# A change to a kernel

A Trainium2 kernel in raw Bass. Each change is traced through the code before it is run; then its result is given, and at the end why.

## The inputs

From the reference program:

~~~python
kernel_name = 'mk_adj_preln_d4_adj_r2_5a9217'
~~~

The reference program's inputs, by name, type and shape:

~~~text
x: float32 [2048, 128]
adj: float32 [2048, 2048]
L0_gnn_weight: float32 [128, 128]
L0_gnn_att_weight: float32 [4, 64]
L2_gnn_W: float32 [3, 128, 128]
L3_gnn_W: float32 [128, 128]
L3_gnn_a: float32 [1, 256]
~~~

## The kernel

This version passes the check below. Parts that the changes do not touch are left out, as marked.

~~~python
import concourse.bass as bass
from concourse import mybir
from contextlib import ExitStack
F32 = mybir.dt.float32
F32R = mybir.dt.float32r
I32 = mybir.dt.int32
BF16 = mybir.dt.bfloat16
ALU = mybir.AluOpType
ACT = mybir.ActivationFunctionType
AX_X = mybir.AxisListType.X
P = 128
N = 2048
T = N // P
D = 128
H = 4
F = D // H
# ... lines 17 to 22 stand in the diff
WC = H * F1 + H
CHUNKS = ((0, 5), (5, 10), (10, 16))
NC = len(CHUNKS)
EPS = 1e-5
# ... lines 27 to 29 left out
def gnn_stack(nc, x, adj, w0, att0, w2, w3, a3, out):
    ctx = ExitStack()
    with ctx:
        def at(name, kb, shape, dt=F32):
            return nc.alloc_sbuf_tensor_at(name, shape, dt, offset=int((kb + LOW) * KB))
        def sem(name):
            return ctx.enter_context(nc.semaphore(name))
        A = at("A", 0, [P, T, N], BF16)
        ATr = at("ATr", 0, [P, T, HALF], F32R)
        AT = at("AT", 64, [P, T, N], BF16)
        X = at("X", 128, [P, T, D])
        WX = at("WX", 136, [P, T, WC])
        WH = WX[:, :, 0:H * F1].rearrange("p t (h f) -> p t h f", f=F1)
        B = 144.5
# ... lines 44 to 48 left out
        h0 = at("h0", B + 52, [P, T, D])
# ... lines 50 to 64 left out
        slots = at("slots", B + 48, [P, T, T])
        G = [at(f"G_{b}", B + 4 * b, [P, T, P], BF16) for b in range(2)]
        zc = [at(f"zc_{b}", B + 8 + 6 * b, [P, NC, H, P]) for b in range(4)]
        wc = [at(f"wc_{b}", B + 32 + 1.75 * b, [P, NC, WC]) for b in range(4)]
        ATc = [at(f"ATc_{b}", B + 39 + 0.75 * b, [P, NC, P], BF16) for b in range(2)]
        mB = [at(f"mB_{b}", [B + 42, B + 52][b], [P, H * P]) for b in range(2)]
        rows = [at(f"rows_{b}", B + 44 + 4 * b, [P, 2, H, P]) for b in range(2)]
        rest0 = at("rest0", B + 52, [P, 4, WC])
        tri = at("tri", B + 54.25, [P, P], BF16)
# ... lines 74 to 90 stand in the diff
        cB3 = at("cB3", 180, [P, N])
        rB3 = at("rB3", 188, [P, N])
        dT = [at(f"dT_{b}", 196 + 2 * b, [P, BANK]) for b in range(2)]
        mx = [at(f"mx_{b}", 200 + 2 * b, [P, BANK]) for b in range(2)]
# ... lines 95 to 103 stand in the diff
        yc = [[at(f"yc_{b}{c}", 152 + 8 * b + 2 * c, [P, BANK]) for c in range(4)] for b in range(2)]
        E01 = at("E01", 168, [P, N])
        Eb = at("Eb", 176, [P, T, P], BF16)
        ATc3 = [at(f"ATc3_{b}", 196 + 1.5 * b, [P, NC, P]) for b in range(2)]
        tc = [at(f"tc_{b}", 199 + 2 * b, [P, BANK]) for b in range(2)]
# ... lines 109 to 117 left out
        ident = const("ident", [P, P])
# ... lines 119 to 132 left out
        W3 = const("W3", [P, D])
        a3B = const("a3B", [P, 2, D])
        W2 = const("W2", [P, 3, D])
        stats = const("stats", [P, T, 6])
        mv = const("mv", [P, T, 2])
        var = const("var", [P, T])
        power = const("power", [P, T])
        rstd = const("rstd", [P, T])
# ... lines 141 to 153 left out
        c3 = const("c3", [P, T])
        c3s = const("c3s", [P, T])
        r3 = const("r3", [P, T])
        inv = const("inv", [P, T])
        deg = const("deg", [P, T])
        bank = [ctx.enter_context(nc.psum_tensor(f"bank{i}", [P, BANK], F32)) for i in range(8)]
# ... lines 160 to 165 left out
        vec = sem("vec")
        h_ready = sem("h_ready")
        var_ready = sem("var_ready")
        rstd_ready = sem("rstd_ready")
        hT_banks = sem("hT_banks")
        hT_ready = sem("hT_ready")
        w2T_banks = sem("w2T_banks")
        w2_ready = sem("w2_ready")
        proj_banks = sem("proj_banks")
        proj_ready = sem("proj_ready")
# ... lines 176 to 208 left out
        g3_used = sem("g3_used")
        rc_seq = sem("rc_seq")
        e3_copied = sem("e3_copied")
# ... lines 212 to 214 left out
        num3_bank = sem("num3_bank")
        ln_ready = sem("ln_ready")
        y_ready = sem("y_ready")
        t_ready = sem("t_ready")
# ... lines 219 to 222 left out
        att3_ready = sem("att3_ready")
        att3_used = sem("att3_used")
        un3_kept = sem("un3_kept")
# ... lines 226 to 233 left out
        oT_ready = sem("oT_ready")
        o_turned = sem("o_turned")
        o_kept = sem("o_kept")
# ... lines 237 to 242 stand in the diff
        z_ready = sem("z_ready")
        den_ready = sem("den_ready")
        lo_ready = sem("lo_ready")
# ... lines 246 to 259 left out
        dmax = sem("dmax")
        x_final = sem("x_final")
        passed = sem("passed")
# ... lines 263 to 269 stand in the diff
        def choose(engine, layer, by_slots, over_all):
            first = layer == 0
            engine.wait_ge(choice, 2 if first else 3)
            flag = engine.alloc_register(f"dense_{layer}_" + str(engine.engine).split(".")[-1])
# ... lines 274 to 300 left out
        def steps(engine, lead, follow, turn=None):
            lead(0, 0, 0)
            for half in range(2):
# ... lines 304 to 314 left out
                follow(s0 + T - 1, T - 1, 1, half)
        block = ctx.enter_context(nc.Block())
        @block.sync
        def _(sp):
            sp.dma_start(X[:, :, :], x.rearrange("(t p) f -> p t f", p=P)).then_inc(x_loaded, 16)
            def load(it, b):
                sp.dma_start(a32[b][:, :], adj[bass.ds(it * P, P), :]).then_inc(a_loaded[b], 16)
            load(0, 0)
            load(1, 1)
            with sp.Fori(1, HT) as g:
# ... lines 325 to 333 stand in the diff
                pool.sem_inc(free, count)
            nc.gpsimd.memset(ones[:, :], 1.0).then_inc(const_ready, 1)
            nc.gpsimd.memset(zeros[:, :], 0.0).then_inc(const_ready, 1)
            nc.gpsimd.memset(power[:, :], -0.5).then_inc(const_ready, 1)
# ... lines 338 to 340 left out
            nc.gpsimd.affine_select(out=ident[:, :], in_=ones[:, :], compare_op=ALU.is_equal, fill=0.0, base=0,
                                    pattern=[[-1, P]], channel_multiplier=1).then_inc(const_ready, 1)
# ... lines 343 to 350 stand in the diff
                if not isinstance(n, int):
                    apart(pool)
                nc.gpsimd.tensor_tensor(dst[:, :].rearrange("p (t q) -> p t q", q=P),
                                        ident[:, :].unsqueeze(1).to_broadcast([P, 4, P]),
                                        col.unsqueeze(2).to_broadcast([P, 4, P]), ALU.mult).then_inc(diag_ready, 1)
            rstd_of(0)
            pool.wait_ge(logits_ready, 1)
            nc.gpsimd.affine_select(out=tri[:, :], in_=onesb[:, :], compare_op=ALU.is_ge, fill=0.0, base=0,
                                    pattern=[[1, P]], channel_multiplier=-1).then_inc(pieces0_ready, 1)
            count = 1
            for q in range(4):
                ts = slice(4 * q, 4 * q + 4)
# ... lines 363 to 374 left out
            def over_all():
# ... lines 376 to 379 left out
                with pool.Fori(0, 2) as g:
                    for e in range(2):
                        h = 2 * g + e
                        pool.wait_ge(oT_ready, 4 * g + 2 * e + 2)
                        nc.gpsimd.tensor_copy(whc[e][:, :, :], WH[:, :, bass.ds(h, 1), :].rearrange("p t o f -> p t (o f)")).then_inc(cur_ready, 1)
                        nc.gpsimd.tensor_copy(cc[e][:, :], c1col[:, bass.ds(h, 1), :].rearrange("p o t -> p (o t)")).then_inc(cur_ready, 1)
                        nc.gpsimd.tensor_copy(cc2[e][:, :], c2col[:, bass.ds(h, 1), :].rearrange("p o t -> p (o t)")).then_inc(cur_ready, 1)
                        for half in range(2):
                            for k in range(4):
                                col = (pmcol, p2col)[k // 2]
# ... lines 390 to 393 left out
            def row_diagonals(it, b):
                for k, col in enumerate((pcol, mcol)):
# ... lines 396 to 398 left out
                    nc.gpsimd.tensor_tensor(rows[b % 2][:, k, :, :],
                                            ident[:, :].unsqueeze(1).to_broadcast([P, H, P]),
                                            col[:, bass.ds(it, 1), :].rearrange("p o h -> p (o h)").unsqueeze(2)
                                            .to_broadcast([P, H, P]), ALU.mult).then_inc(rows_ready, 1)
# ... lines 403 to 405 left out
            def less_m(it, b):
# ... lines 407 to 409 left out
                nc.gpsimd.tensor_tensor(z, z, mB[b % 2][:, :].unsqueeze(1).to_broadcast([P, NC, H * P]),
                                        ALU.subtract).then_inc(zc_less, 1)
# ... lines 412 to 477 left out
        def _(act):
# ... lines 479 to 485 left out
            def turn_h(dst, use):
                for q in range(4):
                    act.wait_ge(hT_banks, 4 * use + q + 1)
                    nc.scalar.copy(dst[:, q * BANK:(q + 1) * BANK], bank[q][:, :]).then_inc(hT_ready, 1)
            def convert(g, b):
                act.wait_ge(a_loaded[b], 16 * g + 16)
                nc.scalar.copy(A[:, bass.ds(2 * g + b, 1), :].rearrange("p o n -> p (o n)"), a32[b][:, :]).then_inc(a_ready, 1)
# ... lines 493 to 498 left out
            def over_all():
                for n in range(16):
                    act.wait_ge(bc_bank, n + 1)
                    nc.scalar.copy(cB[n // 4][:, (n % 4) * BANK:(n % 4 + 1) * BANK], bank[4 + n % 2][:, :]).then_inc(bc_copied, 1)
                with act.Fori(0, 2) as g:
                    for e in range(2):
                        for half in range(2):
                            u = 4 * g + 2 * e + half
                            for k in range(4):
# ... lines 508 to 510 left out
                                nc.scalar.copy((pmB, p2B)[k // 2][:, lo:lo + BANK], bank[4 + k % 2][:, :]).then_inc(bc_copied, 1)
# ... lines 512 to 521 left out
                            nc.scalar.copy(oT[half][:, BANK:HALF], bank[2 * half + 1][0:F1, :]).then_inc(oT_ready, 1)
            def slot_logits(it, b):
                act.wait_ge(gathered, it + 3)
                act.wait_ge(pc_used, it + 1)
                nc.scalar.copy(wc[b][:, :, :].rearrange("p c w -> p (c w)"), bank[b % 2][:, 0:NC * WC]).then_inc(w_copied, 1)
                act.wait_ge(rows_bank, 2 * it + 6)
                act.wait_ge(zc_less, it + 1)
                nc.scalar.copy(mB[b % 2][:, :], bank[5][:, :]).then_inc(m_copied, 1)
# ... lines 530 to 535 left out
            def copy_output(it):
# ... lines 537 to 539 left out
                nc.scalar.copy(Oc[:, bass.ds(it, 1), :, :].rearrange("p o h f -> p (o h f)"),
# ... lines 541 to 546 left out
                    copy_output(it - 1)
            def by_slots():
                rounds(act, slot_logits, slot_exp)
# ... lines 550 to 572 stand in the diff
            act.wait_ge(bc_copied, 56)
            def over_all3():
                def den_step(s, jt, b):
                    act.wait_ge(num_bank, 2 * s + 2)
                    for q in range(2):
# ... lines 578 to 581 left out
                        nc.scalar.copy(den_hi[b][:, HT * q:HT * q + HT, :], z).then_inc(den_ready, 1)
                def dT_step(s, jt, b, half):
# ... lines 584 to 591 left out
                    nc.scalar.copy(xwc[b][:, :], XW[:, bass.ds(jt, 1), :].rearrange("p o f -> p (o f)")).then_inc(xw_cur, 1)
                steps(act, den_step, dT_step)
                for q in range(4):
                    act.wait_ge(u_bank, q + 1)
                    nc.scalar.copy(uT[:, q * BANK:(q + 1) * BANK], bank[4 + q][:, :]).then_inc(uT_ready, 1)
                for q in range(4):
                    act.wait_ge(u_turned, q + 1)
                    nc.scalar.copy(Un[:, 4 * q:4 * q + 4, :].rearrange("p t f -> p (t f)"), bank[q][:, :]).then_inc(un_ready, 1)
            def exp_er(it, b):
                act.wait_ge(e3_copied, it + 3)
# ... lines 602 to 604 left out
            def exp_u(it, b, c):
                act.wait_ge(e3_copied, it + 3)
                act.wait_ge(num3_bank, 4 * it + 4)
                nc.scalar.activation(denc[b][:, c, :], cB3[:, :], ACT.Exp, bias=rc[b][:, c:c + 1]).then_inc(u3_ready, 1)
            def exp_ln(it, b, c):
                n = 4 * it + c
                act.wait_ge(num3_bank, n + 9)
                act.wait_ge(att3_used, n + 1)
# ... lines 613 to 628 left out
            def by_slots3():
                nc.scalar.preload_act_table_set("natural_log_exp_and_others")
                nc.scalar.activation(E01[:, :], cB3[:, :], ACT.Exp, scale=0.01).then_inc(e01_ready, 1)
                exp_er(0, 0)
                for c in range(NC):
                    exp_u(0, 0, c)
# ... lines 635 to 646 stand in the diff
            def broadcast(dg, n, b):
                pe.wait_ge(diag_ready, n + 1)
                if not isinstance(n, int) or n >= 2:
                    pe.wait_ge(bc_copied, n - 1)
                nc.tensor.matmul(bank[4 + b][:, :], ones[:, :], dg[b][:, :], start=True, stop=True).then_inc(bc_bank, 1)
            pe.wait_ge(const_ready, 7)
            turn_h(h0, 0, 0)
            pe.wait_ge(w_loaded, 80)
            for k in range(3):
                last = nc.tensor.transpose(bank[6][:, P * k:P * k + P], W2[:, k, :], ident[:, :])
            last.then_inc(w2T_banks, 1)
            pe.wait_ge(w2_ready, 1)
            for t in range(T):
                pe.wait_ge(hT_ready, t // 4 + 1)
                last = nc.tensor.matmul(bank[4 + t // 4][:, P * (t % 4):P * (t % 4) + P], hT0[:, P * t:P * t + P],
                                        W0[:, :], start=True, stop=True)
                if t % 4 == 3:
                    last.then_inc(proj_banks, 1)
            pe.wait_ge(proj_ready, 4)
# ... lines 666 to 670 left out
            nc.tensor.matmul(bank[5][0:2 * H, 0:P], ext[:, :], ident[:, :], start=True, stop=True).then_inc(ext_bank, 1)
            pe.wait_ge(ext_ready, 2)
            nc.tensor.matmul(bank[5][:, 0:2 * H], ones[0:2 * H, :], exd[:, :], start=True, stop=True).then_inc(ext_bank, 1)
            pe.wait_ge(hT_ready, 4)
# ... lines 675 to 767 left out
            def by_slots():
                pe.wait_ge(pieces0_ready, 17)
                broadcast_rows(0, 0)
                gather(0, 0)
# ... lines 772 to 807 stand in the diff
            pe.wait_ge(bc_copied, 56)
            pe.wait_ge(over_ready, 2)
            nc.tensor.matmul(bank[7][:, 0:1], ones[:, :], over3[:, :], start=True, stop=True).then_inc(over_bank, 1)
            def over_all3():
                for c in range(4):
                    last = nc.tensor.matmul(bank[4 + c][:, :], zeros[:, :], zeros[:, 0:1].to_broadcast([P, BANK]),
                                            start=True, stop=False)
                def num_step(s, jt, b):
                    pe.wait_ge(lo_ready, 2 * s + 2)
                    pe.wait_ge(num_free, 2 * s + 2)
                    for kt in range(T):
                        if isinstance(s, int) and s % T == 0:
                            pe.wait_ge(atr_ready, s + kt + 1)
# ... lines 821 to 845 left out
            def gather3(it, b):
                pe.wait_ge(g3_ready, it + 1)
                pe.wait_ge(e3_copied, it + 1)
# ... lines 849 to 858 left out
                last.then_inc(g3_used, 1)
            def num3(it, b, c):
                pe.wait_ge(denc_ready, 3 * it + 3)
                pe.wait_ge(t_ready, 4 * it + c + 1)
# ... lines 863 to 867 left out
                last.then_inc(num3_bank, 1)
            def u3(it, b, c):
                pe.wait_ge(att3_ready, 4 * it + c + 9)
                if c == 0:
                    pe.wait_ge(un3_kept, it + 1)
# ... lines 873 to 875 left out
                last.then_inc(att3_used, 1)
# ... lines 877 to 883 left out
            def by_slots3():
                pe.wait_ge(rp_ready, 5)
                gather3(0, 0)
                gather3(1, 1)
                sweep(pe, tile3)
# ... lines 889 to 895 stand in the diff
            def then(instruction):
# ... lines 897 to 931 stand in the diff
            for q in range(4):
                dve.wait_ge(proj_banks, q + 1)
                nc.vector.tensor_copy(WH[:, 4 * q:4 * q + 4, :, 0:F],
                                      bank[4 + q][:, :].rearrange("p (t h f) -> p t h f", t=4, h=H)).then_inc(proj_ready, 1)
            dve.wait_ge(proj_ready, 4)
            pr = h0[:, :, :].rearrange("p t (h f) -> p t h f", h=H)
            for k, col in enumerate((pcol, ccol)):
                then(nc.vector.tensor_tensor(pr, WH[:, :, :, 0:F],
                                             attB[:, :, F * k:F * k + F].unsqueeze(1).to_broadcast([P, T, H, F]), ALU.mult))
# ... lines 941 to 943 left out
            dve.sem_inc(logits_ready, 1)
# ... lines 945 to 948 left out
            nc.vector.tensor_scalar(ext[:, H:2 * H], ext[:, H:2 * H], -1.0, None, ALU.mult).then_inc(ext_ready, 1)
            dve.wait_ge(ext_bank, 1)
            then(nc.vector.tensor_reduce(exm[:, :], bank[5][0:2 * H, 0:P], AX_X, ALU.max))
            nc.vector.tensor_scalar(exd[:, :], ident[0:2 * H, 0:2 * H], exm[:, 0:1], None, ALU.mult).then_inc(ext_ready, 1)
# ... lines 953 to 963 left out
            dve.sem_inc(guard_ready, 1)
# ... lines 965 to 982 left out
            dve.sem_inc(over_ready, 1)
# ... lines 984 to 999 left out
            def over_all():
# ... lines 1001 to 1019 left out
                nc.vector.tensor_tensor(p2col[:, :, :].rearrange("p h t -> p t h"),
                                        p2col[:, :, :].rearrange("p h t -> p t h"), mcol[:, :, :],
                                        ALU.subtract).then_inc(guard_ready, 1)
                dve.wait_ge(at_copied, 2 * T + 4)
                with dve.Fori(0, 2) as g:
                    for e in range(2):
                        for half in range(2):
                            u = 4 * g + 2 * e + half
                            for jt in range(T):
# ... lines 1029 to 1037 left out
                                dve.sem_inc(uv_free, 1)
# ... lines 1039 to 1044 left out
            def one_hot(it, b):
# ... lines 1046 to 1048 left out
                nc.vector.tensor_tensor(G[b % 2][:, :, :], iota[:, :].unsqueeze(1).to_broadcast([P, T, P]),
                                        slotb[:, bass.ds(it, 1), :].rearrange("p o j -> p (o j)").unsqueeze(2)
                                        .to_broadcast([P, T, P]), ALU.is_equal).then_inc(g_ready, 1)
            def edges_and_leaky(it, b):
# ... lines 1053 to 1060 left out
                nc.vector.scalar_tensor_tensor(z, z, 0.2, z, ALU.mult, ALU.max).then_inc(zc_leaky, 1)
# ... lines 1062 to 1072 left out
            before, after = done[0], []
            def counted(part):
                def run():
                    done[0] = before
                    part()
                    after.append(done[0])
                    if done[0] < after[0]:
                        dve.sem_inc(vec, after[0] - done[0])
# ... lines 1081 to 1122 stand in the diff
            then(nc.vector.tensor_tensor(inv[:, :], inv[:, :], deg[:, :], ALU.max))
            then(nc.vector.tensor_reduce(over3[:, :], inv[:, :], AX_X, ALU.max))
            then(nc.vector.tensor_scalar(over3[:, :], over3[:, :], 100.0, None, ALU.is_gt))
            nc.vector.tensor_tensor(over3[:, :], over3[:, :], over[:, :], ALU.max).then_inc(over_ready, 1)
# ... lines 1127 to 1132 stand in the diff
                        nc.vector.scalar_tensor_tensor(zb[q][:, :, :], zb[q][:, :, :], 0.01, zb[q][:, :, :], ALU.mult,
                                                       ALU.max).then_inc(leaky_ready, 1)
                def rec_step(s, jt, b, half):
                    dve.wait_ge(att_free, s + 2)
                    for c in range(2):
# ... lines 1138 to 1142 left out
                        nc.vector.scalar_tensor_tensor(dT[c][:, :], bank[2 * b + c][:, :], 0.0, dT[c][:, :],
                                                       ALU.not_equal, ALU.mult).then_inc(num_free, 1)
                        dve.wait_ge(rec_seq, 2 * s + c + 1)
                        dve.wait_ge(num_free, 2 * s + c + 5)
                        nc.vector.reciprocal(mx[c][:, :], mx[c][:, :]).then_inc(rec_ready, 1)
# ... lines 1148 to 1152 left out
            def one_hot3(it, b):
                dve.wait_ge(g3_used, it + 1)
                if not isinstance(it, int):
                    apart(dve)
                nc.vector.tensor_tensor(G3[b][:, :, :], iota[:, :].unsqueeze(1).to_broadcast([P, T, P]),
                                        slotb[:, bass.ds(it, 1), :].rearrange("p o j -> p (o j)").unsqueeze(2)
                                        .to_broadcast([P, T, P]), ALU.is_equal).then_inc(g3_ready, 1)
            def edges3(it, b):
                dve.wait_ge(g3_used, it + 3)
                dve.wait_ge(num3_bank, 4 * it + 4)
                nc.vector.tensor_copy(ATc3[b][:, :, :].rearrange("p c i -> p (c i)"), bank[4 + b][:, 0:NC * P])
                pieces = bank[4 + b][:, NC * P:NC * P + 3 * NC].rearrange("p (c k) -> p c k", k=3)
# ... lines 1165 to 1167 left out
                nc.vector.tensor_copy(r_of, pieces[:, :, 2:3]).then_inc(rc_seq, 1)
                dve.wait_ge(rc_seq, 3 * it + 1)
                nc.vector.tensor_tensor(r_of, r_of, pieces[:, :, 1:2], ALU.add).then_inc(rc_seq, 1)
                dve.wait_ge(rc_seq, 3 * it + 2)
                nc.vector.tensor_tensor(r_of, r_of, pieces[:, :, 0:1], ALU.add).then_inc(rc_seq, 1)
                dve.wait_ge(rc_seq, 3 * it + 3)
                dve.sem_inc(e3_copied, 1)
            def den3(it, b, c):
                dve.wait_ge(er_ready, it + 1)
                dve.wait_ge(u3_ready, 3 * it + c + 1)
                nc.vector.scalar_tensor_tensor(denc[b][:, c, :], E01[:, :], er[b][:, c:c + 1], denc[b][:, c, :],
                                               ALU.mult, ALU.max).then_inc(denc_ready, 1)
            def newton3(it, b, c):
# ... lines 1181 to 1184 left out
                nc.vector.tensor_tensor(tc[c % 2][:, :], bank[c][:, :], yc[b][c][:, :], ALU.mult).then_inc(t_ready, 1)
                dve.wait_ge(t_ready, n + 5)
                nc.vector.scalar_tensor_tensor(yc[b][c][:, :], tc[c % 2][:, :], 2.0, yc[b][c][:, :], ALU.subtract,
                                               ALU.mult).then_inc(s_ready, 1)
            def leaky3(it, b):
                dve.wait_ge(z3_ready, it + 1)
                z = dTc[b][:, :, :].rearrange("p j i -> p (j i)")
                nc.vector.scalar_tensor_tensor(z, z, 0.01, z, ALU.mult, ALU.max).then_inc(z3_leaky, 1)
            def keep3(it, b):
                dve.wait_ge(att3_used, 4 * it + 12)
                if not isinstance(it, int):
                    apart(dve)
                nc.vector.tensor_tensor(Un[:, bass.ds(it, 1), :].rearrange("p o f -> p (o f)"), bank[6 + b][:, 0:D],
                                        mk[:, bass.ds(it, 1)].to_broadcast([P, D]), ALU.mult).then_inc(un3_kept, 1)
# ... lines 1199 to 1212 left out
            def by_slots3():
                nc.vector.tensor_copy(rp[:, :, 0:1], r3[:, :].unsqueeze(2)).then_inc(rp_ready, 1)
                nc.vector.memset(Eb[:, :, :], 0.0).then_inc(rp_ready, 1)
                dve.wait_ge(rp_ready, 2)
                nc.vector.tensor_tensor(r3[:, :].unsqueeze(2), r3[:, :].unsqueeze(2), rp[:, :, 0:1],
                                        ALU.subtract).then_inc(rp_ready, 1)
                dve.wait_ge(rp_ready, 3)
                nc.vector.tensor_copy(rp[:, :, 1:2], r3[:, :].unsqueeze(2)).then_inc(rp_ready, 1)
                nc.vector.tensor_scalar(Eb[:, :, P - 1:P], mk[:, :].unsqueeze(2), 1.0, None, ALU.add)
                dve.wait_ge(rp_ready, 4)
                nc.vector.tensor_tensor(rp[:, :, 2:3], r3[:, :].unsqueeze(2), rp[:, :, 1:2],
                                        ALU.subtract).then_inc(rp_ready, 1)
# ... lines 1225 to 1229 left out
                    den3(0, 0, c)
                leaky3(0, 0)
                sweep(dve, tile3)
# ... lines 1233 to 1243 stand in the diff
    import concourse.bacc as bacc
    from concourse import mybir as mb
    from concourse.bass_utils import run_bass_kernel_spmd
# ... lines 1247 to 1256 left out
~~~

## The check

Each version is built for the chip and then run in the instruction-level simulator with its race detector on. The run must end, and the outputs must be finite and agree with the reference within bounds. A version can fail by a data race, a semaphore race, a deadlock, NaN or inf, wrong values, a read of memory that it has not written, or a refusal by the build. The simulator fills memory that was never written with NaN and refuses most reads of bytes that still belong to an earlier tile.

## Change 1, to the kernel above

~~~diff
--- before.py
+++ after.py
@@ -17,6 +17,8 @@
 F1 = F + 1
 HALF = N // 2
 HT = T // 2
+GT = 4
+NG = T // GT
 BANK = 512
 PW = 3 * D + 2
 PC = 3 * D + 1
@@ -74,17 +76,19 @@
         some = at("some", B + 54.75, [P, T, T], BF16)
         whp = at("whp", B + 55.25, [P, T, 3, WC], BF16)
         Os = at("Os", B + 29, [P, T, H, F1])
-        acc = at("acc", B + 15, [P, T, PC])
-        pcs = at("pcs", B + 39.5, [P, T, PW], BF16)
+        accs = [at(f"accs_{b}", B + 15.5 + 6.03125 * b, [P, GT, PC]) for b in range(2)]
+        pcs2 = at("pcs2", B + 27.75, [P, T, PW], BF16)
+        pcs = at("pcs", B + 39.875, [P, T, PW], BF16)
         h1 = at("h1", B + 52, [P, T, D])
-        s1 = at("s1", B + 60, [P, T, D])
-        hT2 = at("hT2", B + 60, [P, N])
         ys = at("ys", 136, [P, T, 3 * D])
+        sg = at("sg", B + 60, [P, GT, D])
+        rest = at("rest", B + 62, [P, GT, D])
+        hTs = [at(f"hTs_{b}", B + 64 + 2 * b, [P, BANK]) for b in range(2)]
+        sg3 = at("sg3", B + 27.75, [P, GT, D])
+        hTs3 = [at(f"hTs3_{b}", B + 29.75 + 2 * b, [P, BANK]) for b in range(2)]
+        pr3 = at("pr3", B + 33.75, [P, GT, D])
         den_hi = [at(f"den_hi_{b}", 136 + 8 * b, [P, T, P], F32R) for b in range(2)]
         den_lo = [at(f"den_lo_{b}", 152 + 8 * b, [P, T, P], F32R) for b in range(2)]
-        h3 = at("h3", 152, [P, T, D])
-        hT3 = at("hT3", 160, [P, N])
-        pr3 = at("pr3", 136, [P, T, D])
         zb = [at(f"zb_{b}", 168 + 4 * b, [P, HT, P]) for b in range(2)]
         dv = [at(f"dv_{b}", 176 + 2 * b, [P, BANK]) for b in range(2)]
         diag3 = [at(f"diag3_{b}", 168 + 2 * b, [P, BANK]) for b in range(2)]
@@ -95,9 +99,10 @@
         XW = at("XW", 204, [P, T, D])
         uT = at("uT", 136, [P, N])
         Un = at("Un", 144, [P, T, D])
-        acc3 = at("acc3", 152, [P, T, PC])
+        accs3 = [at(f"accs3_{b}", 152 + 6.03125 * b, [P, GT, PC]) for b in range(2)]
         pcs3 = at("pcs3", 176.5, [P, T, PW], BF16)
-        s3 = [at("s3_0", 189, [P, T, D]), at("s3_1", 197, [P, T, D])]
+        s3 = at("s3", 189, [P, GT, D])
+        rest3 = at("rest3", 191, [P, GT, D])
         denc = [at(f"denc_{b}", 24 * b, [P, NC, N]) for b in range(2)]
         dTc = [at(f"dTc_{b}", 48 + 8 * b, [P, T, P]) for b in range(2)]
         G3 = [at(f"G3_{b}", 136 + 4 * b, [P, T, P], BF16) for b in range(2)]
@@ -237,6 +242,7 @@
         pieces_ready = sem("pieces_ready")
         mm_bank = sem("mm_bank")
         mm_copied = sem("mm_copied")
+        acc_used = sem("acc_used")
         atr_ready = sem("atr_ready")
         half_done = sem("half_done")
         xw_cur = sem("xw_cur")
@@ -263,7 +269,7 @@
         stored = sem("stored")
         CREDIT = {uv_free: 2, p_free: 2, oT_ready: 4, o_turned: 2, o_kept: 2, at_copied: 4, mm_copied: 2,
                   some_ready: 2, gathered: 2, w_copied: 2, e_copied: 2, rows_bank: 4, zc_less: 2, pc_ready: 4,
-                  g3_used: 2, e3_copied: 2, num3_bank: 8, t_ready: 4, att3_ready: 8, att3_used: 8, un3_kept: 2,
+                  g3_used: 2, e3_copied: 2, num3_bank: 8, acc_used: 2, t_ready: 4, att3_ready: 8, att3_used: 8, un3_kept: 2,
                   pc_used: 4, zc_ready: 2, num_bank: 4, num_free: 4, att_ready: 2, att_free: 2}
         def apart(engine):
             engine.sem_inc(passed, 1)
@@ -325,9 +331,12 @@
                 for b in range(2):
                     sp.wait_ge(a_ready, 2 * g + b - 1)
                     load(2 * g + b, b)
-            sp.wait_ge(x_final, 1)
-            sp.dma_start(out.rearrange("(t p) f -> p t f", p=P), X[:, :, :]).then_inc(stored, 16)
-            sp.wait_ge(stored, 16)
+            outT = out.rearrange("(t p) f -> p t f", p=P)
+            for q in range(NG):
+                ts = slice(GT * q, GT * q + GT)
+                sp.wait_ge(x_final, q + 1)
+                sp.dma_start(outT[:, ts, :], X[:, ts, :]).then_inc(stored, 16)
+            sp.wait_ge(stored, 16 * NG)
         @block.gpsimd
         def _(pool):
             for free, count in CREDIT.items():
@@ -343,8 +352,10 @@
             pool.wait_ge(const_ready, 6)
             nc.gpsimd.tensor_copy(identb[:, :], ident[:, :]).then_inc(const_ready, 1)
             def rstd_of(layer):
-                pool.wait_ge(var_ready, layer + 1)
-                nc.gpsimd.tensor_tensor(rstd[:, :], var[:, :], power[:, :], ALU.pow).then_inc(rstd_ready, 1)
+                for q in range(NG):
+                    ts = slice(GT * q, GT * q + GT)
+                    pool.wait_ge(var_ready, NG * layer + q + 1)
+                    nc.gpsimd.tensor_tensor(rstd[:, ts], var[:, ts], power[:, ts], ALU.pow).then_inc(rstd_ready, 1)
             def diagonal(dst, col, n):
                 if not isinstance(n, int) or n >= 2:
                     pool.wait_ge(bc_bank, n - 1)
@@ -550,23 +561,39 @@
                 copy_output(T - 1)
                 act.sem_inc(bc_copied, 48)
             choose(act, 0, by_slots, over_all)
-            def products(dst, base):
-                with act.Fori(0, HT) as g:
-                    for b in range(2):
-                        act.wait_ge(mm_bank, base + 2 * g + b + 1)
-                        nc.scalar.copy(dst[:, bass.ds(2 * g + b, 1), :].rearrange("p o n -> p (o n)"),
-                                       bank[b][:, 0:PC]).then_inc(mm_copied, 1)
-            products(acc, 0)
-            turn_h(hT2, 1)
-            for t in range(T):
-                act.wait_ge(proj_banks, 4 + t + 1)
-                nc.scalar.copy(ys[:, t, :], bank[4 + t % 4][:, 0:3 * D]).then_inc(proj_ready, 1)
-            products(acc, T)
-            products(acc, 2 * T)
-            turn_h(hT3, 2)
-            for q in range(4):
+            def products(dst, number, columns, turned=None, projected=None):
+                for q in range(NG):
+                    act.wait_ge(acc_used, NG * number + q + 1)
+                    with act.Fori(0, GT // 2) as g:
+                        for b in range(2):
+                            act.wait_ge(mm_bank, T * number + GT * q + 2 * g + b + 1)
+                            nc.scalar.copy(dst[q % 2][:, bass.ds(2 * g + b, 1), 0:columns].rearrange("p o n -> p (o n)"),
+                                           bank[b][:, 0:columns]).then_inc(mm_copied, 1)
+                    if turned is not None and q >= 1:
+                        turned(q - 1)
+                    if turned is not None and q >= 2:
+                        projected(q - 2)
+                if turned is not None:
+                    projected(NG - 2)
+                    turned(NG - 1)
+                    projected(NG - 1)
+            def turned_group(dst, use):
+                def run(q):
+                    act.wait_ge(hT_banks, 4 * use + q + 1)
+                    if q >= 2:
+                        act.wait_ge(proj_banks, (4 + GT * (q - 1)) if use == 1 else (4 + T + q - 1))
+                    nc.scalar.copy(dst[q % 2][:, :], bank[2 + q % 2][:, :]).then_inc(hT_ready, 1)
+                return run
+            def projected2(q):
+                for t in range(GT * q, GT * q + GT):
+                    act.wait_ge(proj_banks, 4 + t + 1)
+                    nc.scalar.copy(ys[:, t, :], bank[4 + t % 4][:, 0:3 * D]).then_inc(proj_ready, 1)
+            def projected3(q):
                 act.wait_ge(proj_banks, 4 + T + q + 1)
-                nc.scalar.copy(XW[:, 4 * q:4 * q + 4, :].rearrange("p t f -> p (t f)"), bank[4 + q][:, :]).then_inc(proj_ready, 1)
+                nc.scalar.copy(XW[:, GT * q:GT * q + GT, :].rearrange("p t f -> p (t f)"), bank[4 + q][:, :]).then_inc(proj_ready, 1)
+            products(accs, 0, PC, turned_group(hTs, 1), projected2)
+            products(accs, 1, 3 * D)
+            products(accs, 2, 3 * D, turned_group(hTs3, 2), projected3)
             for k in range(8):
                 act.wait_ge(bc_bank, 48 + k + 1)
                 nc.scalar.copy((cB3, rB3)[k // 4][:, (k % 4) * BANK:(k % 4 + 1) * BANK], bank[4 + k % 2][:, :]).then_inc(bc_copied, 1)
@@ -635,12 +662,12 @@
                 exp_dT(0, 0)
                 sweep(act, tile3)
             choose(act, 3, by_slots3, over_all3)
-            products(acc3, 3 * T)
+            products(accs3, 3, 3 * D)
         @block.tensor
         def _(pe):
             def turn_h(src, layer, use):
-                pe.wait_ge(h_ready, layer + 1)
                 for t in range(T):
+                    pe.wait_ge(h_ready, NG * layer + t // GT + 1)
                     last = nc.tensor.transpose(bank[t // 4][:, P * (t % 4):P * (t % 4) + P], src[:, t, :], ident[:, :])
                     if t % 4 == 3:
                         last.then_inc(hT_banks, 1)
@@ -772,36 +799,52 @@
                 rounds(pe, prepare, slot_output)
                 pe.sem_inc(bc_bank, 48)
             choose(pe, 0, by_slots, over_all)
-            def product(adjacency, pieces, number):
-                pe.wait_ge(pieces_ready, number + 1)
-                base = T * number
-                with pe.Fori(0, HT) as g:
-                    for b in range(2):
-                        i = 2 * g + b
-                        pe.wait_ge(mm_copied, base + i + 1)
-                        for kt in range(T):
-                            last = nc.tensor.matmul(bank[b][:, 0:PC], adjacency[:, kt, bass.ds(i * P, P)],
-                                                    pieces[:, kt, 0:PC], start=kt == 0, stop=kt == T - 1)
-                        last.then_inc(mm_bank, 1)
-            product(A, pcs, 0)
-            pe.wait_ge(mm_copied, T + 2)
-            turn_h(h1, 2, 1)
-            for t in range(T):
-                pe.wait_ge(hT_ready, 4 + t // 4 + 1)
-                if t >= 4:
-                    pe.wait_ge(proj_ready, 4 + t - 3)
-                nc.tensor.matmul(bank[4 + t % 4][:, 0:3 * D], hT2[:, P * t:P * t + P],
-                                 W2[:, :, :].rearrange("p k o -> p (k o)"), start=True, stop=True).then_inc(proj_banks, 1)
-            product(AT, pcs, 1)
-            product(AT, pcs, 2)
-            pe.wait_ge(mm_copied, 3 * T + 2)
-            turn_h(h3, 3, 2)
-            for t in range(T):
-                pe.wait_ge(hT_ready, 8 + t // 4 + 1)
-                last = nc.tensor.matmul(bank[4 + t // 4][:, P * (t % 4):P * (t % 4) + P], hT3[:, P * t:P * t + P],
-                                        W3[:, :], start=True, stop=True)
-                if t % 4 == 3:
-                    last.then_inc(proj_banks, 1)
+            def product(adjacency, pieces, number, columns, turn=None, project=None):
+                pe.wait_ge(pieces_ready, NG * number + NG)
+                for q in range(NG):
+                    with pe.Fori(0, GT // 2) as g:
+                        for b in range(2):
+                            pe.wait_ge(mm_copied, T * number + GT * q + 2 * g + b + 1)
+                            for kt in range(T):
+                                last = nc.tensor.matmul(bank[b][:, 0:columns],
+                                                        adjacency[:, kt, bass.ds((GT * q + 2 * g + b) * P, P)],
+                                                        pieces[:, kt, 0:columns], start=kt == 0, stop=kt == T - 1)
+                            last.then_inc(mm_bank, 1)
+                    if turn is not None and q >= 1:
+                        turn(q - 1)
+                    if turn is not None and q >= 2:
+                        project(q - 2)
+                if turn is not None:
+                    project(NG - 2)
+                    turn(NG - 1)
+                    project(NG - 1)
+            def turn_group(layer, use):
+                def run(q):
+                    pe.wait_ge(h_ready, NG * layer + q + 1)
+                    if q >= 2:
+                        pe.wait_ge(hT_ready, 4 * use + q - 1)
+                    for k in range(GT):
+                        last = nc.tensor.transpose(bank[2 + q % 2][:, P * k:P * k + P], h1[:, GT * q + k, :], ident[:, :])
+                    last.then_inc(hT_banks, 1)
+                return run
+            def project2(q):
+                pe.wait_ge(hT_ready, 4 + q + 1)
+                for t in range(GT * q, GT * q + GT):
+                    if t >= 4:
+                        pe.wait_ge(proj_ready, 4 + t - 3)
+                    k = t % GT
+                    nc.tensor.matmul(bank[4 + t % 4][:, 0:3 * D], hTs[q % 2][:, P * k:P * k + P],
+                                     W2[:, :, :].rearrange("p k o -> p (k o)"), start=True, stop=True).then_inc(proj_banks, 1)
+            def project3(q):
+                pe.wait_ge(hT_ready, 8 + q + 1)
+                for k in range(GT):
+                    last = nc.tensor.matmul(bank[4 + q][:, P * k:P * k + P], hTs3[q % 2][:, P * k:P * k + P],
+                                            W3[:, :], start=True, stop=True)
+                last.then_inc(proj_banks, 1)
+            product(A, pcs, 0, PC, turn_group(2, 1), project2)
+            product(AT, pcs2, 1, 3 * D)
+            pe.wait_ge(proj_ready, 4 + T)
+            product(AT, pcs, 2, 3 * D, turn_group(3, 2), project3)
             pe.wait_ge(proj_ready, 8 + T)
             for k in range(8):
                 broadcast(diag3, 48 + k, k % 2)
@@ -889,7 +932,7 @@
                 for c in range(4):
                     u3(T - 1, 1, c)
             choose(pe, 3, by_slots3, over_all3)
-            product(AT, pcs3, 3)
+            product(AT, pcs3, 3, 3 * D)
         @block.vector
         def _(dve):
             done = [0]
@@ -897,35 +940,42 @@
                 done[0] += 1
                 instruction.then_inc(vec, 1)
                 dve.wait_ge(vec, done[0])
-            def layernorm(layer, dst):
-                for t in range(T):
+            def group(q):
+                return slice(GT * q, GT * q + GT)
+            def moments(q):
+                for t in range(GT * q, GT * q + GT):
                     last = nc.vector.bn_stats(stats[:, t, :], X[:, t, :])
                 then(last)
-                for t in range(T):
+                for t in range(GT * q, GT * q + GT):
                     last = nc.vector.bn_aggr(mv[:, t, :], stats[:, t, :])
                 then(last)
-                nc.vector.tensor_scalar(var[:, :], mv[:, :, 1:2].rearrange("p t o -> p (t o)"), EPS, None,
+                nc.vector.tensor_scalar(var[:, group(q)], mv[:, group(q), 1:2].rearrange("p t o -> p (t o)"), EPS, None,
                                         ALU.add).then_inc(var_ready, 1)
-                dve.wait_ge(rstd_ready, layer + 1)
-                for t in range(T):
+            def normal(layer, q, dst):
+                dve.wait_ge(rstd_ready, NG * layer + q + 1)
+                for t in range(GT * q, GT * q + GT):
                     last = nc.vector.tensor_scalar(dst[:, t, :], X[:, t, :], mv[:, t, 0:1], rstd[:, t:t + 1],
                                                    ALU.subtract, ALU.mult)
                 then(last)
-                done[0] += 1
-                nc.vector.tensor_scalar(dst[:, :, :], dst[:, :, :], 0.0, None, ALU.max).then_inc(vec, 1)
-                dve.wait_ge(vec, done[0])
+                then(nc.vector.tensor_scalar(dst[:, group(q), :], dst[:, group(q), :], 0.0, None, ALU.max))
                 dve.sem_inc(h_ready, 1)
-            def split(src, dst, rest):
-                then(nc.vector.tensor_copy(dst[:, :, 0:D], src))
-                then(nc.vector.tensor_tensor(rest[:, :, :], src, dst[:, :, 0:D], ALU.subtract))
-                then(nc.vector.tensor_copy(dst[:, :, D:2 * D], rest[:, :, :]))
-                nc.vector.tensor_tensor(dst[:, :, 2 * D:3 * D], rest[:, :, :], dst[:, :, D:2 * D],
-                                        ALU.subtract).then_inc(pieces_ready, 1)
-            def join(src, dst):
-                then(nc.vector.tensor_tensor(dst[:, :, :], src[:, :, 2 * D:3 * D], src[:, :, D:2 * D], ALU.add))
-                then(nc.vector.tensor_tensor(dst[:, :, :], dst[:, :, :], src[:, :, 0:D], ALU.add))
+            def split(src, dst, q, tmp):
+                d = dst[:, group(q), :]
+                then(nc.vector.tensor_copy(d[:, :, 0:D], src))
+                then(nc.vector.tensor_tensor(tmp[:, :, :], src, d[:, :, 0:D], ALU.subtract))
+                then(nc.vector.tensor_copy(d[:, :, D:2 * D], tmp[:, :, :]))
+                then(nc.vector.tensor_tensor(d[:, :, 2 * D:3 * D], tmp[:, :, :], d[:, :, D:2 * D], ALU.subtract))
+                dve.sem_inc(pieces_ready, 1)
+            def join(src, number, q, dst):
+                a = src[q % 2]
+                then(nc.vector.tensor_tensor(dst[:, :, :], a[:, :, 2 * D:3 * D], a[:, :, D:2 * D], ALU.add))
+                then(nc.vector.tensor_tensor(dst[:, :, :], dst[:, :, :], a[:, :, 0:D], ALU.add))
+                dve.sem_inc(acc_used, 1)
             dve.wait_ge(x_loaded, 16)
-            layernorm(0, h0)
+            for q in range(NG):
+                moments(q)
+            for q in range(NG):
+                normal(0, q, h0)
             dve.wait_ge(w2T_banks, 1)
             then(nc.vector.tensor_copy(W2[:, :, :].rearrange("p k o -> p (k o)"), bank[6][:, 0:3 * D]))
             nc.vector.tensor_tensor(W2[:, 0, :], W2[:, 0, :], W2[:, 2, :], ALU.subtract).then_inc(w2_ready, 1)
@@ -1081,42 +1131,61 @@
                     done[0] = after[0]
                 return run
             choose(dve, 0, counted(by_slots), counted(over_all))
-            layernorm(1, h1)
+            for q in range(NG):
+                moments(q)
             then(nc.vector.memset(pcs[:, :, 3 * D:PW], 1.0))
-            split(h1[:, :, :], pcs, s1)
-            dve.wait_ge(mm_copied, T + 2)
-            dg = acc[:, :, 3 * D:PC].rearrange("p t o -> p (t o)")
-            then(nc.vector.tensor_scalar(inv[:, :], dg, 0.0, None, ALU.is_equal))
-            then(nc.vector.tensor_tensor(deg[:, :], dg, inv[:, :], ALU.add))
-            then(nc.vector.reciprocal(deg[:, :], deg[:, :]))
-            then(nc.vector.tensor_scalar(inv[:, :], dg, 0.0, None, ALU.not_equal))
-            then(nc.vector.tensor_tensor(inv[:, :], inv[:, :], deg[:, :], ALU.mult))
-            join(acc, s1)
-            then(nc.vector.tensor_tensor(s1[:, :, :], s1[:, :, :], inv[:, :].unsqueeze(2).to_broadcast([P, T, D]),
-                                         ALU.mult))
-            then(nc.vector.tensor_tensor(X[:, :, :], X[:, :, :], s1[:, :, :], ALU.add))
-            layernorm(2, h1)
-            def narrow(half, tiles):
-                for kt in tiles:
-                    nc.vector.tensor_copy(ATr[:, kt, :], AT[:, kt, HALF * half:HALF * half + HALF]).then_inc(atr_ready, 1)
-            dve.wait_ge(proj_ready, 4 + T)
-            split(ys[:, :, 2 * D:3 * D], pcs, s1)
-            narrow(0, range(T))
-            dve.wait_ge(mm_copied, 2 * T + 2)
-            join(acc, s1)
-            then(nc.vector.scalar_tensor_tensor(s1[:, :, :], s1[:, :, :], 2.0, ys[:, :, D:2 * D], ALU.mult, ALU.add))
-            split(s1[:, :, :], pcs, h1)
-            dve.wait_ge(mm_copied, 3 * T + 2)
-            join(acc, s1)
-            then(nc.vector.tensor_tensor(s1[:, :, :], s1[:, :, :], ys[:, :, 0:D], ALU.add))
-            then(nc.vector.tensor_tensor(X[:, :, :], X[:, :, :], s1[:, :, :], ALU.add))
-            layernorm(3, h3)
-            dve.wait_ge(proj_ready, 8 + T)
-            for k, col in enumerate((c3, r3)):
-                then(nc.vector.tensor_tensor(pr3[:, :, :], XW[:, :, :],
-                                             a3B[:, k:k + 1, :].to_broadcast([P, T, D]), ALU.mult))
-                last = nc.vector.tensor_reduce(col[:, :], pr3[:, :, :], AX_X, ALU.add)
-                then(last)
+            for q in range(NG):
+                normal(1, q, h1)
+                split(h1[:, group(q), :], pcs, q, rest)
+            def layer1(q):
+                dve.wait_ge(mm_copied, GT * q + GT + 2)
+                gq = group(q)
+                dg = accs[q % 2][:, :, 3 * D:PC].rearrange("p t o -> p (t o)")
+                then(nc.vector.tensor_scalar(inv[:, gq], dg, 0.0, None, ALU.is_equal))
+                then(nc.vector.tensor_tensor(deg[:, gq], dg, inv[:, gq], ALU.add))
+                then(nc.vector.reciprocal(deg[:, gq], deg[:, gq]))
+                then(nc.vector.tensor_scalar(inv[:, gq], dg, 0.0, None, ALU.not_equal))
+                then(nc.vector.tensor_tensor(inv[:, gq], inv[:, gq], deg[:, gq], ALU.mult))
+                join(accs, 0, q, sg)
+                then(nc.vector.tensor_tensor(sg[:, :, :], sg[:, :, :], inv[:, gq].unsqueeze(2).to_broadcast([P, GT, D]),
+                                             ALU.mult))
+                then(nc.vector.tensor_tensor(X[:, gq, :], X[:, gq, :], sg[:, :, :], ALU.add))
+                moments(q)
+                normal(2, q, h1)
+            def first_pieces(q):
+                dve.wait_ge(proj_ready, 4 + GT * q + GT)
+                split(ys[:, group(q), 2 * D:3 * D], pcs2, q, rest)
+            for q in range(NG):
+                layer1(q)
+                if q >= 2:
+                    first_pieces(q - 2)
+            for q in range(NG - 2, NG):
+                first_pieces(q)
+            for q in range(NG):
+                dve.wait_ge(mm_copied, T + GT * q + GT + 2)
+                join(accs, 1, q, sg)
+                then(nc.vector.scalar_tensor_tensor(sg[:, :, :], sg[:, :, :], 2.0, ys[:, group(q), D:2 * D], ALU.mult,
+                                                    ALU.add))
+                split(sg[:, :, :], pcs, q, rest)
+            def layer2(q):
+                dve.wait_ge(mm_copied, 2 * T + GT * q + GT + 2)
+                join(accs, 2, q, sg3)
+                then(nc.vector.tensor_tensor(sg3[:, :, :], sg3[:, :, :], ys[:, group(q), 0:D], ALU.add))
+                then(nc.vector.tensor_tensor(X[:, group(q), :], X[:, group(q), :], sg3[:, :, :], ALU.add))
+                moments(q)
+                normal(3, q, h1)
+            def logits3(q):
+                dve.wait_ge(proj_ready, 4 + T + q + 1)
+                for k, col in enumerate((c3, r3)):
+                    then(nc.vector.tensor_tensor(pr3[:, :, :], XW[:, group(q), :],
+                                                 a3B[:, k:k + 1, :].to_broadcast([P, GT, D]), ALU.mult))
+                    then(nc.vector.tensor_reduce(col[:, group(q)], pr3[:, :, :], AX_X, ALU.add))
+            for q in range(NG):
+                layer2(q)
+                if q >= 2:
+                    logits3(q - 2)
+            for q in range(NG - 2, NG):
+                logits3(q)
             nc.vector.tensor_scalar(c3s[:, :], c3[:, :], 0.01, None, ALU.mult).then_inc(logits_ready, 1)
             then(nc.vector.tensor_tensor(inv[:, :], c3[:, :], c3[:, :], ALU.mult))
             then(nc.vector.tensor_tensor(deg[:, :], r3[:, :], r3[:, :], ALU.mult))
@@ -1127,6 +1196,10 @@
             dve.wait_ge(over_bank, 2)
             nc.vector.tensor_scalar(dense3[:, :], bank[7][:, 0:1], 0.0, None, ALU.is_gt).then_inc(choice, 1)
             def over_all3():
+                def narrow(half, tiles):
+                    for kt in tiles:
+                        nc.vector.tensor_copy(ATr[:, kt, :], AT[:, kt, HALF * half:HALF * half + HALF]).then_inc(atr_ready, 1)
+                narrow(0, range(T))
                 def leaky_step(s, jt, b):
                     for q in range(2):
                         dve.wait_ge(z_ready, 2 * s + q + 1)
@@ -1233,11 +1306,13 @@
                 keep3(T - 1, 1)
                 dve.wait_ge(un3_kept, T + 2)
             choose(dve, 3, by_slots3, over_all3)
-            then(nc.vector.memset(pcs3[:, :, 3 * D:PW], 1.0))
-            split(Un[:, :, :], pcs3, s3[0])
-            dve.wait_ge(mm_copied, 4 * T + 2)
-            join(acc3, s3[1])
-            nc.vector.tensor_tensor(X[:, :, :], X[:, :, :], s3[1][:, :, :], ALU.add).then_inc(x_final, 1)
+            for q in range(NG):
+                split(Un[:, group(q), :], pcs3, q, rest3)
+            for q in range(NG):
+                dve.wait_ge(mm_copied, 3 * T + GT * q + GT + 2)
+                join(accs3, 3, q, s3)
+                nc.vector.tensor_tensor(X[:, group(q), :], X[:, group(q), :], s3[:, :, :], ALU.add).then_inc(x_final, 1)
+                dve.wait_ge(x_final, q + 1)
 _INS = ["x", "adj", "L0_gnn_weight", "L0_gnn_att_weight", "L2_gnn_W", "L3_gnn_W", "L3_gnn_a"]
 def kernel(**inputs):
     import numpy as np
~~~

### Trace

1. Hunks in order.
 - Constants: GT = 4, NG = 4.
 - Layout: `accs` (two group buffers), `pcs2`, a moved `pcs`, and `sg`, `rest`, `hTs`, `sg3`, `hTs3`, `pr3`. Full-size `acc`, `s1`, `hT2`, `h3`, `hT3` go.
 - Layer 3 layout: `accs3`, one `s3`, `rest3`.
 - Semaphore `acc_used`, credit 2.
 - SP: output in four DMAs. Pool: `rstd_of` in four groups.
 - ACT: `products` by group, interleaved with `turned_group` (banks 2, 3) and projections (banks 4 to 7).
 - PE: the mirror of that, with `turn_group` reading `h1` for layers 2 and 3.
 - DVE: layernorm split into `moments` and `normal`; `split` and `join` by group; `narrow` moved into `over_all3`; the tail by group.

2. Layer 1 layout, B = 144.5 KB. One `accs` is 4·385·4 = 6160 B, so the pair holds 160 to 166.016 and 166.031 to 172.047. `ys` is 24 KB at 136, ending at 160. `pcs2` is 16·386·2 = 12352 B, 172.25 to 184.3125; `pcs` is 184.375 to 196.4375. `h1` is 8192 B, 196.5 to 204.5; `sg` 204.5 to 206.5; `rest` to 208.5; `hTs` to 212.5. These are mutually disjoint, and the old `hT2` ended at 212.5 too, so the top does not move.

3. PE and ACT in product 0: is there a cycle? PE runs groups 0 and 1, `turn(0)`, group 2, `turn(1)`, `project(0)`, group 3, `turn(2)`, `project(1)`, `project(2)`, `turn(3)`, `project(3)`. ACT copies in the same order. For group 2 ACT needs `acc_used` 3: credit 2 plus the join of `layer1(0)`, which needs `mm_copied` 6, i.e. 2 + 4. `first_pieces(0)` stands before `layer1(3)` and waits for `proj_ready` 8. ACT delivers that in `projected(0)`, before its group 3 copies, so DVE then proceeds to `mm_copied` 18. The order has no cycle.

4. Reuse of the small buffers. `turned(2)` waits for `proj_banks` 4 + 4 = 8, so `project(0)` has read `hTs[0]`; `turned(3)` waits for 12, so `project(1)` has read `hTs[1]`. For use 2 the values are 21 and 22, again `project3(0)` and `project3(1)`. PE reuses bank 2 after `hT_ready` 4·use + 1. `project2` at t = 4 waits for `proj_ready` 5, the copy of tile 0. Before product 2, PE waits for `proj_ready` 20, so banks 4 to 7 are clear for `project3`. Closed.

5. `acc_used` across products: number 1, group 0 waits for 5 = credit 2 + 3 joins, and the third join is the last reader of `accs[0]`. `dg` is read before its own join, with each reader awaited through `then`. Product 3 at q = 3 waits for 16, reached after 14 joins. Closed by `dve.sem_inc(acc_used, 1)` after the second awaited add.

6. Pieces. `pe.wait_ge(pieces_ready, NG * number + NG)` asks for all four groups: 4, 8, 12, 16. Each `split` raises it once after its last awaited write. `pcs` is rewritten for product 2 after DVE has seen `mm_copied` of product 1, so product 0 has finished with it. Products 1 to 3 read 384 columns, so the unwritten ones columns of `pcs2` and `pcs3` are not read. Column 384 is used only in product 0, after the `memset` of `pcs`.

7. `rstd`: pool waits NG·layer + q + 1 and `normal` waits for the same count. Layer 0 does all `moments` first, and later layers are strictly by group. `mv` was awaited by `then` in `moments`. PE's initial `turn_h` waits `h_ready` t//4 + 1. Closed.

8. Layer 2 and 3 temporaries. `sg3`, `hTs3` and `pr3` cover 172.25 to 180.25, over `pcs2`. The first write follows `mm_copied` of product 2, after product 1's reads. `pr3` shares 180 to 180.25 with `cB3`, but `cB3` is filled by broadcasts that follow the logits, after the last `pr3` read. The exact pool lines for `diag3` are left out.

9. XW. `XW = at("XW", 204, [P, T, D])` covers 204 to 212. Its neighbours `sg`, `rest` and `hTs` lie in that range, but their last uses come before product 2: `rest` is last used in the `split` feeding it, and product 2 uses `sg3` and `hTs3`. `h1` covers 196.5 to 204.5, and tile 15 begins at 196.5 + 15·0.5 = 204.0. So `h1[:, 15, :]` and `XW[:, 0, :]` are the same 512 bytes. The old code put layer 3's normalised rows in `h3` at 152, whereas the new `layer2` ends with `normal(3, q, h1)`. Is `h1` tile 15 written after XW tile 0?

10. Order of the two writes. ACT's `projected3(0)` runs at q = 2 of product 2 and writes XW tiles 0 to 3, raising `proj_ready` to 21. On DVE, q = 2 runs `layer2(2)`, then `logits3(0)`, which waits for `4 + T + q + 1` = 21 and reads XW group 0. Only then comes q = 3: `layer2(3)` runs `normal(3, 3, h1)`, writing `dst[:, 15, :]` and applying the max over group 3. XW tile 0 is therefore replaced by normalised, rectified features of tile 15. Nothing copies XW tile 0 again: `projected3(1..3)` write tiles 4 to 15.

11. Is this a race instead? The DVE write follows the XW write through the `proj_ready` wait, and follows its own awaited reads of XW. PE reads `h1` tile 15 after `h_ready` 16. The earlier layer 2 contents of tile 15 were transposed before `proj_ready` 20. Both writes and the known reads are ordered, so the overlap gives finite wrong data.

12. Is the damage used? `c3` and `r3` for group 0 were computed before the clobber and are right. XW itself is the layer 3 value matrix: ACT copies `XW[:, bass.ds(jt, 1), :]` into `xwc` for jt = 0 in the dense branch. In the slot branch the body of `u3` is left out, but it must form the attended sum from the projected features, and XW is their only printed holder. `Un` then reaches X. 128 source nodes carry features that were not multiplied by W3, far outside rounding.

13. Remaining places. `accs3` ends at 164.05, above `Un` (144 to 152); `pcs3` ends near 188.56, `s3` is 189 to 191, `rest3` 191 to 193: disjoint. `narrow` inside `over_all3` writes ATr over A after product 0, the last reader of A. SP waits `x_final` per group and `stored` only at 64, the full sum of four DMAs; the Trainium skill's DMA page warns that an intermediate count does not show which bytes landed, and no intermediate value is used.

14. Forecast: the handshakes close, so the run should end without a race. The certain fault is the 512-byte overlap of `h1` tile 15 with XW tile 0, written in the damaging order on every schedule. The output should be finite and wrong.

Verdict before the run: it gives wrong values (chance of passing: 4 in 100).

### Result

The version read memory that it had not written, or went out of bounds.

~~~text
RuntimeError: Attempt to read data for sbuf tensor XW_139 (id: 96) accessed memory that's potentially conflicting with
  - h1_113 (line 36, 
~~~

## Trying a fix

Steps 9 and 10 found this fault: the tensor read, `XW_139` (id 96), is the `XW` and the conflicting `h1_113` the `h1` they set against each other; the message is cut after "line 36,". Layer 3's rows need a home clear of `XW`; region `A`, idle after product 0, is one.

~~~diff
--- before.py
+++ after.py
@@ -88,4 +88,5 @@
         hTs3 = [at(f"hTs3_{b}", B + 29.75 + 2 * b, [P, BANK]) for b in range(2)]
         pr3 = at("pr3", B + 33.75, [P, GT, D])
+        h3 = at("h3", 0, [P, T, D])
         den_hi = [at(f"den_hi_{b}", 136 + 8 * b, [P, T, P], F32R) for b in range(2)]
         den_lo = [at(f"den_lo_{b}", 152 + 8 * b, [P, T, P], F32R) for b in range(2)]
@@ -819,5 +820,5 @@
                     turn(NG - 1)
                     project(NG - 1)
-            def turn_group(layer, use):
+            def turn_group(src, layer, use):
                 def run(q):
                     pe.wait_ge(h_ready, NG * layer + q + 1)
@@ -825,5 +826,5 @@
                         pe.wait_ge(hT_ready, 4 * use + q - 1)
                     for k in range(GT):
-                        last = nc.tensor.transpose(bank[2 + q % 2][:, P * k:P * k + P], h1[:, GT * q + k, :], ident[:, :])
+                        last = nc.tensor.transpose(bank[2 + q % 2][:, P * k:P * k + P], src[:, GT * q + k, :], ident[:, :])
                     last.then_inc(hT_banks, 1)
                 return run
@@ -842,8 +843,8 @@
                                             W3[:, :], start=True, stop=True)
                 last.then_inc(proj_banks, 1)
-            product(A, pcs, 0, PC, turn_group(2, 1), project2)
+            product(A, pcs, 0, PC, turn_group(h1, 2, 1), project2)
             product(AT, pcs2, 1, 3 * D)
             pe.wait_ge(proj_ready, 4 + T)
-            product(AT, pcs, 2, 3 * D, turn_group(3, 2), project3)
+            product(AT, pcs, 2, 3 * D, turn_group(h3, 3, 2), project3)
             pe.wait_ge(proj_ready, 8 + T)
             for k in range(8):
@@ -1174,5 +1175,5 @@
                 then(nc.vector.tensor_tensor(X[:, group(q), :], X[:, group(q), :], sg3[:, :, :], ALU.add))
                 moments(q)
-                normal(3, q, h1)
+                normal(3, q, h3)
             def logits3(q):
                 dve.wait_ge(proj_ready, 4 + T + q + 1)
~~~

`h3` takes 0 to 8 KB. Its first write follows `mm_copied` of product 2, so product 0 has read `A`; `ATr` and `denc` are written there only after the layer 3 choice, which follows the last transposes. `XW` then has no later writer from `h1`. Risks are a left-out tensor in that region, or another fault hidden behind the first read of `XW`; the handshakes traced so far make both moderate. Chance of passing: 84 in 100.

The patched version passed the check.

The run confirms that the refused read is gone in the simulator; the patched version was not run on a chip. In the layout `h1` tile 15 and `XW` tile 0 still share 512 bytes, but `h1` is no longer written after `XW`. The patch cures the fault, since layer 3's rows no longer enter `XW`'s bytes, and it keeps the whole grouped order. No added semaphore or wait was needed. Starting `XW` at 204.5 would also clear `h1` and end at 212.5, where `hTs` ends, but left-out buffers may lie there; that is untested.

## Why change 1 failed

The check's own text decides the kind of failure: the simulator refuses most reads of bytes that still belong to an earlier tile, and here the read of the clobbered `XW` tile 0 stops the run before values are compared. The first read of `XW`, in `logits3(0)`, comes before the overwrite, and `logits3(1)` to `logits3(3)` read only tiles 4 to 15, so the refused read is likely in the attention branch taken.

Before the change `h1` stood at `B + 52` too. There `layernorm(3, h3)` wrote at 152 KB, and the last use of `h1`, as scratch in `split(s1[:, :, :], pcs, h1)`, preceded the XW copies.

The old code also shows that the data of `A` is no longer needed in product 2: `narrow(0, range(T))` filled 0 to 64 KB before the wait for product 1's results.

A chip would be harmed (not run): by the code's order the layer 3 features of 128 nodes are replaced, and nothing in the printed code would report it.

The trace in hindsight. Steps 9 and 10 reached the cause. The slip is in steps 11 and 14, "the overlap gives finite wrong data" and "The output should be finite and wrong". They assumed that the simulator would carry the clobbered bytes on to the comparison.

The check's own text says otherwise, and `h1` and `XW` are two separately named allocations. Step 12 had even followed the damage to a later read through the name `XW`, `XW[:, bass.ds(jt, 1), :]` at jt = 0. Asking who last wrote those bytes would have given the memory-read verdict.

Step 2 calls its list mutually disjoint, which is true of that list, but it left XW out; step 9 supplied it. Step 9 puts all of `hTs` inside the range of `XW`, but `hTs_1` runs to 212.5 and `XW` ends at 212; this changes nothing in the argument. Step 7 is also wrong, harmlessly, that the layers after layer 0 go strictly by group: layer 1 too runs `moments(q)` for all four groups before its first `normal(1, q, h1)`, and the counts still match.

To carry over. When a change gives an old buffer a new, later use, compare its byte range with every fixed-offset buffer live at that time. Where the later read goes through another tensor's name, expect this simulator to refuse most such reads before it compares values.
